# A change to a kernel

A Trainium2 kernel in raw Bass. Each change is traced through the code before it is run; then its result is given, and at the end why.

## The inputs

From the reference program:

~~~python
kernel_name = 'mk_adaln_ffn_d2_seqx_r4_6dad5e'
~~~

The reference program's inputs, by name, type and shape:

~~~text
x: float32 [8, 256, 1024]
itok_B_0_7: int32 [8]
itok_B_0_23: int32 [8]
L0_cond_W: float32 [1024, 1024]
L0_cond_Wr: float32 [8, 1024]
L0_cond_A: float32 [8, 16, 1024]
L0_cond_B: float32 [8, 1024, 16]
L0_ffn_route_w: float32 [8, 1024]
L0_ffn_A: float32 [8, 16, 1024]
L0_ffn_Bw: float32 [8, 1024, 16]
L1_cond_W: float32 [1024, 1024]
L1_cond_b: float32 [1024]
L1_cond_lora_As: float32 [32, 1024, 16]
L1_cond_lora_Bs: float32 [32, 16, 1024]
L1_ffn_W_base: float32 [1024, 1024]
L1_ffn_b_base: float32 [1024]
L1_ffn_W_router: float32 [8, 1024]
L1_ffn_A: float32 [8, 16, 1024]
L1_ffn_B: float32 [8, 1024, 16]
~~~

## The kernel

This version passes the check below. Parts that the changes do not touch are left out, as marked.

~~~python
from contextlib import ExitStack
import concourse.bass as bass
from concourse import mybir
P = 128
F32 = mybir.dt.float32
F32R = mybir.dt.float32r
U32 = mybir.dt.uint32
I32 = mybir.dt.int32
ALU = mybir.AluOpType
ACT = mybir.ActivationFunctionType
NB, TPB, K, E, R, D = 8, 2, 8, 8, 16, 1024
ER = E * R
RC = E + ER
MC = RC + D
ZC = R + RC
DW = 256
SW = (R + MC - DW) // 2
KH = K // 2
Y_OF = [(0, DW - ZC), (DW - ZC, SW), (DW - ZC + SW, SW)]
CHUNKS = [(0, DW - R), (DW - R, SW), (DW - R + SW, SW)]
def adaln_ffn(nc, xT, lang_ids, slot_ids, W0, R0, A0, B0, Bw, W1, b1, lora_As, lora_Bs, F0, F1, F2, b_base, B1, out):
    C0C = ER + E + RC
    LANG_BIAS = 5.0
    outf = out.rearrange("b s d -> (b s) d")
    fe_hi_dram = nc.dram_tensor("fe_hi_dram", (P + 1, MC), F32, kind="Internal").ap()
    fe_lo_dram = nc.dram_tensor("fe_lo_dram", (P + 1, MC), F32, kind="Internal").ap()
    ctx = ExitStack()
    with ctx:
        def sb(name, shape, dt=F32, where=None):
            return (where or ctx).enter_context(nc.sbuf_tensor(name, shape, dt))
        def twin(name, shape, where=None):
            with ExitStack() as landing:
                raw = sb(f"{name}_raw", shape, where=landing)
            return sb(name, shape, F32R, where), raw
        def sem(name):
            return ctx.enter_context(nc.semaphore(name))
        C0hi = sb("C0hi", [P, K, C0C], F32R)
        C0lo, C0raw = twin("C0lo", [P, K, C0C])
        with ExitStack() as adapters:
            b0hi, (b0lo, b0raw) = sb("b0hi", [P, D], F32R, adapters), twin("b0lo", [P, D], adapters)
        BwThi = sb("BwThi", [P, D], F32R)
        BwTlo, BwTraw = twin("BwTlo", [P, D])
        D0hi = sb("D0hi", [P, RC], F32R)
        D0lo = sb("D0lo", [P, RC], F32R)
        Ebuf = sb("Ebuf", [96, RC], F32R)
        asraw = sb("asraw", [P, K, R])
        ws_hi, ws = [sb("ws_hi0", [P, D], F32R)], [twin("ws_lo0", [P, D])]
        with ExitStack() as fold:
            ws_hi.append(sb("ws_hi1", [P, D], F32R, fold))
            ws.append(twin("ws_lo1", [P, D], fold))
        ws_lo = [t for t, _ in ws]
        ybuf = [sb(f"ybuf{i}", [P, D]) for i in range(2)]
        x_raw0 = sb("x_raw0", [P, 2 * D])
# ... lines 54 to 61 left out
        hs = sb("hs", [P, 96], F32R)
        hg, wh, wz = sb("hg", [P, ER]), sb("wh", [P, ER]), sb("wz", [P, ER])
        hgThi, hgTlo = sb("hgThi", [P, P], F32R), sb("hgTlo", [P, P], F32R)
        whThi, whTlo = sb("whThi", [P, 2 * P], F32R), sb("whTlo", [P, 2 * P], F32R)
        wzThi, wzTlo = sb("wzThi", [P, P], F32R), sb("wzTlo", [P, P], F32R)
        x_raw1 = sb("x_raw1", [P, 2 * D])
        def gate_tiles(n):
            return dict(lg=sb(f"lg{n}", [P, E]), mx=sb(f"mx{n}", [P, 8]), ix=sb(f"ix{n}", [P, 8], U32),
                        ixf=sb(f"ixf{n}", [P, 2]), ex=sb(f"ex{n}", [P, 1]), den=sb(f"den{n}", [P, 1]),
                        w=sb(f"w{n}", [P, 2]), ga=sb(f"ga{n}", [P, E]), gb=sb(f"gb{n}", [P, E]),
                        g=sb(f"g{n}", [P, E]))
        G0, G1, GT = gate_tiles("c"), gate_tiles("f"), gate_tiles("t")
        w1raw = x_raw1[:, D:2 * D]
        G, G_raw = [], []
        def right_factors(p):
            with ExitStack() as raw:
                G_raw.append(sb(f"G_raw{p}", [P, 7, 2, SW], where=raw))
            G.append(sb(f"G{p}", [P, 7, 2, SW], F32R))
# ... lines 80 to 90 left out
        with ExitStack() as first:
            R0T, R0raw = twin("R0T", [P, K, 2 * RC], first)
            R0Thi, R0Tlo, R0raw = R0T[:, :, 0:RC], R0T[:, :, RC:2 * RC], R0raw[:, :, RC:2 * RC]
            bs_hi_t, (bs_lo_t, bs_place) = sb("bs_hi_t", [P, D], F32R, first), twin("bs_lo_t", [P, D], first)
            with ExitStack() as landing:
# ... lines 96 to 112 left out
        slot_early = [sb(f"left{i}", [P, 2, KH * P], F32R) for i in (4, 5)]
        x_raw = [x_raw0, x_raw1]
        LX, LY = [slot_early[0], slot_late], [slot_u[1], slot_u[0]]
        LZ, LV = slot_early[1], slot_u[2]
        banks = ctx.enter_context(nc.psum_tensor("banks", [P, 8, 512], F32))
        p0, pt = banks[:, 3, :], banks[:, 4, :]
        zd = [banks[:, i, 0:DW] for i in (0, 7)]
        ca, cb, cd, ce = (banks[:, i, 0:SW] for i in (5, 1, 2, 6))
        x1w = banks[:, 0, :]
        pt_h1, pt_hg, pt_wz, pt_wh = (pt[:, P * i:P * (i + 1)] for i in range(4))
        ident_ready = sem("ident_ready")
        gp_step = sem("gp_step")
        memsets_done = sem("memsets_done")
        bias_step = sem("bias_step")
        ids_in, lang_in, bcol_in, bbase_in = sem("ids_in"), sem("lang_in"), sem("bcol_in"), sem("bbase_in")
        r0_in, r0_hi, r0_lo = sem("r0_in"), sem("r0_hi"), sem("r0_lo")
        w0_in, w0_hi, w0_lo = [sem(f"w0_in{i}") for i in range(K)], sem("w0_hi"), sem("w0_lo")
        wf_in, wf_hi, wf_lo = [sem(f"wf_in{i}") for i in range(5)], sem("wf_hi"), sem("wf_lo")
        b0_in, b0_hi, b0_lo = sem("b0_in"), sem("b0_hi"), sem("b0_lo")
# ... lines 132 to 137 left out
        c0_used = sem("c0_used")
        c0_half, c0_sum, c0_hi, c0_lo = sem("c0_half"), sem("c0_sum"), sem("c0_hi"), sem("c0_lo")
        d0w_done, d0w_hi, d0w_lo = sem("d0w_done"), sem("d0w_hi"), sem("d0w_lo")
        fe_done, fe_hi, fe_lo, fe_stored = sem("fe_done"), sem("fe_hi"), sem("fe_lo"), sem("fe_stored")
# ... lines 142 to 150 left out
        as_hi, as_lo = sem("as_hi"), sem("as_lo")
        xT_hi, xT_lo = sem("xT_hi"), sem("xT_lo")
        p0_done, h1_done = sem("p0_done"), sem("h1_done")
        g0_step, g1_step, top_step = sem("g0_step"), sem("g1_step"), sem("top_step")
        lg0_ready, lg1_ready, lgt_ready = (sem(n) for n in ("lg0_ready", "lg1_ready", "lgt_ready"))
        maxt_ready = sem("maxt_ready")
        max0_ready, max1_ready = sem("max0_ready"), sem("max1_ready")
        exp0_ready, exp1_ready = sem("exp0_ready"), sem("exp1_ready")
        hg_ready, thg_done, hgT_hi, hgT_lo = sem("hg_ready"), sem("thg_done"), sem("hgT_hi"), sem("hgT_lo")
        z0_done, wh_ready, twh_done = sem("z0_done"), sem("wh_ready"), sem("twh_done")
        whT_hi, whT_lo = sem("whT_hi"), sem("whT_lo")
        x1w_done, x1_sum = sem("x1w_done"), sem("x1_sum")
        m_ident, x2_in = sem("m_ident"), [sem(f"x2_in{i}") for i in range(2)]
        a_hi, a_lo = sem("a_hi"), sem("a_lo")
        s_raw, s_hi, s12_lo, s34_lo = sem("s_raw"), sem("s_hi"), sem("s12_lo"), sem("s34_lo")
        p_done, p1_kept, c_kept = sem("p_done"), sem("p1_kept"), sem("c_kept")
        hs_hi, hs_ready, ths_done, hsT_ready = sem("hs_hi"), sem("hs_ready"), sem("ths_done"), sem("hsT_ready")
        z1_done, wz_ready, twz_done = sem("z1_done"), sem("wz_ready"), sem("twz_done")
        wzT_hi, wzT_lo = sem("wzT_hi"), sem("wzT_lo")
# ... lines 170 to 172 left out
        def rows(t, k):
            return t[:, k * P:(k + 1) * P]
        def y_parts(o):
            parts = []
            for c, (y0, n) in enumerate(Y_OF):
                y, end = max(o * P, y0), min((o + 1) * P, y0 + n)
                if y < end:
                    parts.append((c, y - y0 + (RC if c == 0 else 0), y - o * P, end - y))
            return parts
        def split_of(hi, lo, k):
            return rows(hi, k), rows(lo, k)
        M_BANKS = [0, 5]
        M_ROWS = [p + par * KH for p in range(KH) for par in range(2)]
        LAST = K - 2
        def m_psum(par, c):
            n = CHUNKS[c][1]
            at = 512 - n if c == 0 else 0
            return banks[:, M_BANKS[par] + c, at:at + n]
        def m_count(s, c):
            if s < 2:
                return 2 * c + s + 1
            return 3 * s + c + 1 if s < LAST else 3 * LAST + 2 * c + s - LAST + 1
        B11, B21, B22, T1, T2, T3, T4 = range(7)
        def right(p, which):
            return G[p][:, which, 0, :], G[p][:, which, 1, :]
        def right_raw(p, which):
            return G_raw[p][:, which, 1, :]
        def direct(which, row):
            return Mdir[:, which, row, R:DW]
        def m_lo_at(s, step):
            return 7 * (s // 2) + 3 * (s % 2) + step if s < 4 else 11 + s
        def m_hi_at(s, step):
            return 3 * s + step if s < 4 else 9 + s
        BIAS_PARTS = [(0, 400, 0), (400, 400, 5), (800, MC - 800, 0)]
        def bias_psum(c):
            _, n, bank = BIAS_PARTS[c]
            return banks[:, bank, 0:n]
        C0_BANKS = [3, 5, 3, 5]
        d0w = banks[:, 7, 0:RC]
        def c0_sum_of(g):
            return C0raw[:, 2 * g:2 * g + 2, ER + E:C0C]
        def c0_pair(g, part):
            return banks[:, C0_BANKS[g]:C0_BANKS[g] + 2, part * RC:(part + 1) * RC]
        X1W_FIRST = [p0, pt, p0, pt]
        WF_PARTS = [(0, 0, 2), (0, 2, 4), (1, 0, 4), (0, 4, 8), (1, 4, 8)]
        def wf_part(i, t):
            s, k0, k1 = WF_PARTS[i]
            return t[s][:, k0 * P:k1 * P]
        ws_place = [raw for _, raw in ws]
        F_PARTS = [(0, 0, 2), (0, 2, 4), (0, 4, K), *((c, k, k + 2) for c in (1, 2) for k in range(0, K, 2))]
        def f_part(i, which):
            c, k0, k1 = F_PARTS[i]
            return Wb_of[c][which][:, k0:k1, :]
        def a0_part(t):
            return t[:, :, 0:RC]
        def by_batch(t):
            return t[:, :].rearrange("p (n k) -> p k n", k=K)
        def k_first(t):
            return t[:, :].rearrange("p (k n) -> p k n", k=K)
        def half_of(t, h):
            return t[:, h * KH * P:(h + 1) * KH * P]
        def raw_block(raw, i, j):
            return raw[:, i * D + j * KH * P:i * D + (j + 1) * KH * P]
        def left_of(turn):
            return dict(A11=LX[turn], A21=LY[turn], A12=LZ, A22=LV,
                        S1=LY[1 - turn], S2=LX[1 - turn], S3=LY[turn], S4=LX[turn])
        A_ORDER = [("A11", 0, 0, 2), ("A21", 1, 0, 4), ("A12", 0, 1, 5), ("A22", 1, 1, 3)]
        def dir_y(half):
            return zd[half][:, ZC:DW]
        def raw_quarter(raw, g):
            return raw[:, :].rearrange("p (half k c) -> p k half c", half=2, k=K)[:, 2 * g:2 * g + 2]
        def by_half(t):
            return t.rearrange("p (k half c) -> p k half c", k=2, half=2)
        def wait_earlier(eng, s, n):
            if not isinstance(n, int) or n > 0:
                eng.wait_ge(s, n)
        @block.sync
        def _(sp):
            def load(dst, src, s):
                return sp.dma_start(dst, src).then_inc(s, 16)
            def load_f(i):
                c, k0, k1 = F_PARTS[i]
                load(f_part(i, 2), (F0, F1, F2)[c][k0 // 2] if c else F0[:, k0:k1, :], f_raw_in[i])
            def load_wf(i):
                s, k0, k1 = WF_PARTS[i]
                load(wf_part(i, ws_place), W1[M_ROWS[s]][:, k0 * P:k1 * P], wf_in[i])
            def load_w1(s):
                load(w1raw, W1[M_ROWS[s]], w1_in)
            def load_w0(j):
                load(W0_HOME[j][2][:, :], W0[j], w0_in[j])
# ... lines 263 to 289 left out
            def store_fe(c):
                s = slice(CHUNKS[c][0], CHUNKS[c][0] + CHUNKS[c][1])
                sp.wait_ge(fe_hi, c + 1)
                sp.wait_ge(fe_lo, c + 1)
                sp.dma_start(fe_hi_dram[0:P, s], fe_keep[0][:, s].bitcast(F32)).then_inc(fe_stored, 16)
                sp.dma_start(fe_lo_dram[0:P, s], fe_keep[1][:, s].bitcast(F32)).then_inc(fe_stored, 16)
# ... lines 296 to 320 left out
            def load_e(b):
                for p, src in blocks:
                    sp.dma_start(Ebuf[p:p + R, :].bitcast(F32), src[bass.ds(b * R, R), 0:RC]).then_inc(e_in, 16)
            def load_fb(b):
                for p, src in blocks:
                    sp.dma_start(Fbuf[p:p + R, :].bitcast(F32), src[bass.ds(b * R, R), RC:MC]).then_inc(f_in, 16)
            def load_as(b, guard):
                slot = sp.value_load(ids[0:1, bass.ds(NB + b, 1)], min_val=0, max_val=lora_As.shape[0] - 1)
                src = lora_As[bass.ds(slot, 1), :, :].rearrange("s p (k r) -> p (s k) r", k=K)
                if guard:
                    sp.wait_ge(as_hi, b)
                    sp.wait_ge(as_lo, b)
                sp.dma_start(asraw[:, :, :], src).then_inc(as_in, 16)
            def load_x(b, half, raw):
                load(raw[:, half * D:(half + 1) * D], xT[bass.ds(b, 1), :, half * D:(half + 1) * D]
                     .rearrange("b p c -> p (b c)"), x_in[half])
# ... lines 337 to 347 left out
            for p, src in blocks[0:2]:
                sp.dma_start(Ebuf[p + R:p + R + 1, :].bitcast(F32), src[P:P + 1, 0:RC]).then_inc(e_in, 16)
            sp.wait_ge(m_done, m_count(LAST, 2))
            load(B1raw[:, :], B1, b1_in)
            sp.wait_ge(memsets_done, 3)
            load_fb(0)
            for p, src in blocks[0:2]:
                sp.dma_start(Fbuf[p + R:p + R + 1, :].bitcast(F32), src[P:P + 1, RC:MC]).then_inc(f_in, 16)
            def slot_dmas(b, turn, last, more_x):
                m = b * 2
                def store(half):
                    sp.dma_start(outf[bass.ds(m * P + half * P, P), :], ybuf[half][:, :]).then_inc(y_out[half], 16)
# ... lines 360 to 400 left out
        def _(gp):
# ... lines 402 to 414 left out
            def sub(out_, a, b):
                return gp.tensor_tensor(out_, a, b, ALU.subtract)
            def xT_lo_part(t, half, raw):
                for h in range(2):
                    gp.wait_ge(xT_hi, t * 2 + h - 1)
                    sub(half_of(xs[1], h), raw_block(raw, half, h), half_of(xs[0], h).bitcast(F32)).then_inc(xT_lo, 1)
            def s_lo_part(q, turn, n):
                left = left_of(turn)[("S3", "S4")[n]]
                gp.wait_ge(s_hi, q * 4 + 3 + n)
                sub(left[:, 1, :], raw_block(x_raw[turn], 1, n), left[:, 0, :].bitcast(F32)).then_inc(s34_lo, 1)
# ... lines 425 to 436 left out
            def slot(b, turn, has_a, has_n):
                a, n = b * 2 + 2, b * 2 + 4
                if has_a:
                    gp.wait_ge(hg_ready, a + 1)
                    xT_lo_part(a + 1, 1, x_raw[1 - turn])
                    gp.wait_ge(hg_ready, a + 2)
                s_lo_part(b, turn, 0)
                s_lo_part(b, turn, 1)
                if has_n:
                    gp.wait_ge(wh_ready, a + 2)
                    xT_lo_part(n, 0, x_raw[turn])
            slot(0, 0, True, True)
# ... lines 449 to 451 left out
            slot(NB - 3, 1, True, True)
            slot(NB - 2, 0, True, False)
            slot(NB - 1, 1, False, False)
        @block.scalar
        def _(act):
            def hi_half(done, nth, dst, src, ready):
                act.wait_ge(done, nth)
                act.activation(dst, src, ACT.Copy).then_inc(ready, 1)
            def f_split(i):
                hi_half(f_raw_in[i], 16, f_part(i, 0), f_part(i, 2), f_hi)
            def wf_split(i):
                hi_half(wf_in[i], 16, wf_part(i, ws_hi), wf_part(i, ws_place), wf_hi)
            def w0_split(j):
                hi, _, raw = W0_HOME[j]
                hi_half(w0_in[j], 16, hi[:, :], raw[:, :], w0_hi)
            def x_first(half):
                hi_half(x0_in[half], 16, xT_first[half][0][:, :], x_raw0[:, half * D:(half + 1) * D], xT_hi)
            def w1_split(s):
                hi_half(w1_in, 16 * (s - 1), ws_hi[s % 2][:, :], w1raw, w1_hi)
            def c0_half_part(g):
                hi_half(c0_used, 2 * g + 2, c0_sum_of(g), c0_pair(g, 1), c0_half)
            def c0_part(g):
                hi_half(c0_sum, g + 1, C0hi[:, 2 * g:2 * g + 2, ER + E:C0C], c0_sum_of(g), c0_hi)
            def xT_part(t, half, raw, landed, nth):
                if not isinstance(t, int) or t > 2:
                    act.wait_ge(p0_done, t)
                act.wait_ge(landed, nth)
                for h in range(2):
                    act.activation(half_of(xs[0], h), raw_block(raw, half, h), ACT.Copy).then_inc(xT_hi, 1)
            def exp0(t):
                act.wait_ge(max0_ready, t + 1)
                act.activation(G0["ex"][:, :], G0["mx"][:, 0:1], ACT.Exp, bias=G0["mx"][:, 1:2], scale=-1.0)\
                   .then_inc(exp0_ready, 1)
            def exp1(t):
                act.wait_ge(max1_ready, t + 1)
                act.activation(G1["ex"][:, :], G1["mx"][:, 0:1], ACT.Exp, bias=G1["mx"][:, 1:2], scale=-1.0)\
                   .then_inc(exp1_ready, 1)
            def hgT_part(t):
                wait_earlier(act, z0_done, t)
                hi_half(thg_done, t + 1, hgThi[:, :], pt_hg, hgT_hi)
            def whT_part(t, half):
                wait_earlier(act, x1w_done, (t - half) * 2)
                hi_half(twh_done, t + 1, whThi[:, half * P:(half + 1) * P], pt_wh, whT_hi)
            def a_part(q, turn, nth):
                name, i, j, free = A_ORDER[nth]
                wait_earlier(act, p_done, q * 7 - 7 + free if not isinstance(q, int) or q > 0 else 0)
                hi_half(x1_sum, q * 4 + (2 if nth < 2 else 4), left_of(turn)[name][:, 0, :],
                        raw_block(x_raw[turn], i, j), a_hi)
            def s_part(q, turn, nth):
                name = ("S1", "S2", "S3", "S4")[nth]
                if nth < 2:
                    wait_earlier(act, p_done, q * 7 - 1 + nth if not isinstance(q, int) or q > 0 else 0)
                elif nth == 2:
                    act.wait_ge(h1_done, q * 2 + 2)
                else:
                    act.wait_ge(p_done, q * 7 + 1)
                j = (1, 1, 0, 1)[nth]
                hi_half(s_raw, q * 4 + (1, 3, 2, 4)[nth], left_of(turn)[name][:, 0, :], raw_block(x_raw[turn], 1, j), s_hi)
            def keep_p1(b):
                act.wait_ge(p_done, b * 7 + 1)
                wait_earlier(act, y_out[0], b * 16)
                y0, n = Y_OF[1]
                act.activation(ybuf[0][:, y0:y0 + n], ca, ACT.Copy).then_inc(p1_kept, 1)
            def y_direct(b, half, nth=None):
                act.wait_ge(lora_done, b * 6 + (nth or 3 * half + 1))
                wait_earlier(act, y_out[half], b * 16)
                y0, n = Y_OF[0]
                act.activation(ybuf[half][:, y0:y0 + n], dir_y(half), ACT.Copy).then_inc(y_act, 1)
            def y_c11(b):
                act.wait_ge(p_done, b * 7 + 5)
                act.wait_ge(c_kept, b * 3 + 3)
                y0, n = Y_OF[1]
                act.activation(ybuf[0][:, y0:y0 + n], ca, ACT.Copy).then_inc(y_act, 1)
            def hsT_part(t, half):
                wait_earlier(act, lora_done, t * 3 - 3 if not isinstance(t, int) or t > 1 else 0)
                hi_half(ths_done, t + 1, hsT[half][:, :], pt_h1[0:96, :], hsT_ready)
            def wzT_part(t):
                wait_earlier(act, lora_done, t * 3)
                hi_half(twz_done, t + 1, wzThi[:, :], pt_wz, wzT_hi)
            def as_part(b):
                act.wait_ge(as_in, b * 16 + 16)
                wait_earlier(act, h1_done, b * 2)
                act.activation(Mdir[:, 0, :, 0:R], asraw[:, :, :], ACT.Copy).then_inc(as_hi, 1)
            def keep_fe(c):
                c0, n = CHUNKS[c]
                act.wait_ge(fe_done, c + 1)
                act.activation(fe_keep[0][:, c0:c0 + n], m_psum(0, c), ACT.Copy, scale=2.0).then_inc(fe_hi, 1)
            def keep(out_, src, ready):
                act.activation(out_, src, ACT.Copy).then_inc(ready, 1)
# ... lines 541 to 575 left out
            act.wait_ge(d0w_done, 1)
            act.activation(D0hi[:, :], d0w, ACT.Copy, scale=2.0).then_inc(d0w_hi, 1)
            w0_split(3)
            c0_half_part(0)
# ... lines 580 to 592 left out
            c0_part(3)
            w1_split(3)
            x_first(1)
            hi_half(bw_in, 16, BwThi[:, :], BwTraw[:, :], bw_hi)
            exp0(0)
            hgT_part(0)
            for s in range(2, LAST):
                par, row, p = s % 2, M_ROWS[s], s // 2
                if s == 3:
                    whT_part(0, 0)
                    exp0(1)
                    hgT_part(1)
                if s == 4:
                    whT_part(1, 1)
                act.wait_ge(m_done, m_count(s, 2))
                w1_split(s + 2)
                act.wait_ge(m_ident, s + 1)
                keep(direct(0, row), m_psum(par, 0), m_hi)
                if p == 2:
                    keep(m_raw[:, 2 * par, :], m_psum(par, 1), m_kept)
                    keep(m_raw[:, 2 * par + 1, :], m_psum(par, 2), m_kept)
                elif par == 0:
                    keep(right(p, B11)[0], m_psum(par, 1), m_hi)
# ... lines 616 to 658 left out
            def slot(b, turn, has_a, has_n):
# ... lines 660 to 667 left out
                    if isinstance(b, int) and b == 0:
                        xT_part(a + 1, 1, x_raw[1 - turn], x2_in[1], 16)
                    else:
                        xT_part(a + 1, 1, x_raw[1 - turn], x_in[1], b * 16)
                    hgT_part(a)
                if isinstance(b, int) and b == 0:
                    act.wait_ge(b1_in, 16)
                    act.activation(B1Thi[:, :], B1raw[:, :], ACT.Copy, scale=2.0).then_inc(b1_hi, 1)
                s_part(b, turn, 2)
                hsT_part(m, 0)
                hsT_part(m + 1, 1)
                if has_a:
                    whT_part(a, 0)
                exp1(m)
                keep_p1(b)
                s_part(b, turn, 3)
                exp1(m + 1)
                wzT_part(m)
                if has_a:
                    exp0(a + 1)
                    hgT_part(a + 1)
                if has_n:
                    xT_part(n, 0, x_raw[turn], x_in[0], b * 16 + 16)
                y_direct(b, 0)
                wzT_part(m + 1)
                if has_a:
                    whT_part(a + 1, 1)
                    as_part(b + 1)
                    a_part(q, 1 - turn, 0)
                    a_part(q, 1 - turn, 1)
                y_c11(b)
                if has_a:
                    a_part(q, 1 - turn, 2)
# ... lines 701 to 708 left out
            slot(NB - 3, 1, True, True)
            slot(NB - 2, 0, True, False)
            slot(NB - 1, 1, False, False)
        @block.vector
        def _(dve):
            def lo(out_, src, hi, scale=1.0):
                return dve.scalar_tensor_tensor(out=out_, in0=src, scalar=scale, in1=hi.bitcast(F32),
                                                op0=ALU.mult, op1=ALU.subtract)
            def lo_in(hi_ready, nth, low, raw, hi, ready, scale=1.0):
                dve.wait_ge(hi_ready, nth)
                lo(low, raw, hi, scale).then_inc(ready, 1)
            def f_split(i):
                lo_in(f_hi, i + 1, f_part(i, 1), f_part(i, 2), f_part(i, 0), f_lo)
            def wf_split(i):
                lo_in(wf_hi, i + 1, wf_part(i, ws_lo), wf_part(i, ws_place), wf_part(i, ws_hi), wf_lo)
            def w0_split(j):
                hi, low, raw = W0_HOME[j]
                lo_in(w0_hi, j + 1, low[:, :], raw[:, :], hi[:, :], w0_lo)
            def x_first(half):
                dve.wait_ge(xT_hi, half + 1)
                lo(xT_first[half][1][:, :], x_raw0[:, half * D:(half + 1) * D], xT_first[half][0][:, :]).then_inc(xT_lo, 1)
            def w1_split(s):
                dve.wait_ge(w1_hi, s - 1)
                lo(ws_lo[s % 2][:, :], w1raw, ws_hi[s % 2][:, :]).then_inc(w1_lo, 1)
# ... lines 733 to 737 left out
            def c0_add(g):
                dve.wait_ge(c0_half, g + 1)
                dve.tensor_tensor(c0_sum_of(g), c0_pair(g, 0), c0_sum_of(g), ALU.add).then_inc(c0_sum, 1)
            def c0_part(g):
                k = slice(2 * g, 2 * g + 2)
                lo_in(c0_hi, g + 1, C0lo[:, k, ER + E:C0C], c0_sum_of(g), C0hi[:, k, ER + E:C0C], c0_lo)
            def language_bias():
                dve.wait_ge(lang_in, 16)
                dve.tensor_copy(langf[:, :], lang[:, :]).then_inc(bias_step, 1)
                dve.wait_ge(bias_step, 3)
                dve.wait_ge(gp_step, 2)
                for b in range(NB):
                    dve.tensor_scalar(bias[:, b * E:(b + 1) * E], iota[:, :], langf[:, b:b + 1], LANG_BIAS,
                                      ALU.is_equal, ALU.mult).then_inc(bias_step, 1)
                dve.wait_ge(bias_step, 3 + NB)
            G_STEPS = 8
            def iota_there():
                dve.wait_ge(gp_step, 2)
            def spread(out_, h, g):
                return dve.tensor_tensor(out_.rearrange("p (e r) -> p e r", e=E), h.rearrange("p (e r) -> p e r", e=E),
                                         g[:, :].unsqueeze(2).broadcast_to([P, E, R]), ALU.mult)
            def gates0(t, b, meanwhile=None):
                dve.wait_ge(p0_done, t + 1)
                dve.tensor_tensor(G0["lg"][:, :], p0[:, ER:ER + E], bias[:, bass.ds(b * E, E)], ALU.add).then_inc(lg0_ready, 1)
                iota_there()
                dve.wait_ge(lg0_ready, t + 1)
                gates_from(G0, G0["lg"][:, :], t, g0_step, max0_ready, exp0_ready, meanwhile)
                wait_earlier(dve, thg_done, t)
                spread(hg[:, :], p0[:, 0:ER], G0["g"]).then_inc(hg_ready, 1)
            def gates_from(G, logits, t, step, max_ready, exp_ready, meanwhile=None):
                def at(n):
                    dve.wait_ge(step, t * G_STEPS + n)
                dve.max(G["mx"][:, :], logits).then_inc(max_ready, 1)
                iota_there()
                dve.wait_ge(max_ready, t + 1)
                dve.max_index(G["ix"][:, :], G["mx"][:, :], logits).then_inc(step, 1)
                at(1)
                dve.tensor_copy(G["ixf"][:, :], G["ix"][:, 0:2]).then_inc(step, 1)
                if meanwhile:
                    meanwhile()
                dve.wait_ge(exp_ready, t + 1)
                dve.tensor_scalar(G["den"][:, :], G["ex"][:, :], 1.0, None, ALU.add).then_inc(step, 1)
                at(3)
                dve.reciprocal(G["w"][:, 0:1], G["den"][:, :]).then_inc(step, 1)
                at(4)
                dve.tensor_tensor(G["w"][:, 1:2], G["ex"][:, :], G["w"][:, 0:1], ALU.mult).then_inc(step, 1)
                dve.tensor_scalar(G["ga"][:, :], iota[:, :], G["ixf"][:, 0:1], G["w"][:, 0:1],
                                  ALU.is_equal, ALU.mult).then_inc(step, 1)
                at(5)
                dve.tensor_scalar(G["gb"][:, :], iota[:, :], G["ixf"][:, 1:2], G["w"][:, 1:2],
                                  ALU.is_equal, ALU.mult).then_inc(step, 1)
                at(7)
                dve.tensor_tensor(G["g"][:, :], G["ga"][:, :], G["gb"][:, :], ALU.add).then_inc(step, 1)
                at(8)
            def gates1(t, half, meanwhile):
                dve.wait_ge(z1_done, t + 1)
                dve.tensor_copy(G1["lg"][:, :], zd[half][:, R:R + E]).then_inc(lg1_ready, 1)
                iota_there()
                dve.wait_ge(lg1_ready, t + 1)
                gates_from(G1, G1["lg"][:, :], t, g1_step, max1_ready, exp1_ready, meanwhile)
                wait_earlier(dve, twz_done, t)
                spread(wz[:, :], zd[half][:, R + E:ZC], G1["g"]).then_inc(wz_ready, 1)
            def top1(t):
                TOP = 3
                def at(n):
                    dve.wait_ge(top_step, t * TOP + n)
                z = ER + E
                dve.wait_ge(z0_done, t + 1)
                dve.tensor_copy(GT["lg"][:, :], p0[:, z:z + E]).then_inc(lgt_ready, 1)
                iota_there()
                dve.wait_ge(lgt_ready, t + 1)
                dve.max(GT["mx"][:, :], GT["lg"][:, :]).then_inc(maxt_ready, 1)
                iota_there()
                dve.wait_ge(maxt_ready, t + 1)
                dve.max_index(GT["ix"][:, :], GT["mx"][:, :], GT["lg"][:, :]).then_inc(top_step, 1)
                at(1)
                dve.tensor_copy(GT["ixf"][:, :], GT["ix"][:, 0:2]).then_inc(top_step, 1)
                at(2)
                dve.tensor_scalar(GT["g"][:, :], iota[:, :], GT["ixf"][:, 0:1], GT["mx"][:, 0:1],
                                  ALU.is_equal, ALU.mult).then_inc(top_step, 1)
                at(3)
                wait_earlier(dve, twh_done, t)
                spread(wh[:, :], p0[:, z + E:C0C], GT["g"]).then_inc(wh_ready, 1)
            def hgT_part(t):
                dve.wait_ge(hgT_hi, t + 1)
                lo(hgTlo[:, :], pt_hg, hgThi[:, :]).then_inc(hgT_lo, 1)
            def whT_part(t, half):
                dve.wait_ge(whT_hi, t + 1)
                s = slice(half * P, (half + 1) * P)
                lo(whTlo[:, s], pt_wh, whThi[:, s]).then_inc(whT_lo, 1)
            def wzT_part(t):
                dve.wait_ge(wzT_hi, t + 1)
                lo(wzTlo[:, :], pt_wz, wzThi[:, :]).then_inc(wzT_lo, 1)
            def x1_add(q, g, raw, bank=x1w):
                dve.wait_ge(x1w_done, q * 4 + g + 1)
                dve.tensor_tensor(raw_quarter(raw, g), by_half(bank), raw_quarter(raw, g), ALU.add).then_inc(x1_sum, 1)
            def a_part(q, turn, nth, place=None):
                name, i, j, _ = A_ORDER[nth]
                left = left_of(turn)[name]
                dve.wait_ge(a_hi, q * 4 + (nth if place is None else place) + 1)
                lo(left[:, 1, :], raw_block(x_raw[turn], i, j), left[:, 0, :]).then_inc(a_lo, 1)
            def s_part(q, turn, nth):
                left = left_of(turn)[("S1", "S2")[nth]]
                dve.wait_ge(s_hi, q * 4 + nth + 1)
                lo(left[:, 1, :], raw_block(x_raw[turn], 1, 1), left[:, 0, :]).then_inc(s12_lo, 1)
            def s_sums(q, turn, nths):
                raw = x_raw[turn]
                A11r, A12r, A21r, A22r = (raw_block(raw, i, j) for i in range(2) for j in range(2))
                for nth in nths:
                    if nth == 0:
                        dve.wait_ge(a_lo, q * 4 + 4)
                        dve.tensor_tensor(A22r, A21r, A22r, ALU.add).then_inc(s_raw, 1)
                    elif nth == 1:
                        dve.tensor_tensor(A21r, A11r, A21r, ALU.subtract).then_inc(s_raw, 1)
# ... lines 852 to 857 left out
            def add_y(tile, part, bank, base, ready):
                y0, n = Y_OF[part]
                return dve.tensor_tensor(ybuf[tile][:, y0:y0 + n], bank, base, ALU.add).then_inc(ready, 1)
            def p1_of():
                y0, n = Y_OF[1]
                return ybuf[0][:, y0:y0 + n]
            def keep_p16(b):
                dve.wait_ge(p_done, b * 7 + 2)
                dve.wait_ge(p1_kept, b + 1)
                wait_earlier(dve, y_out[0], b * 16)
                add_y(0, 2, cb, p1_of(), c_kept)
            def keep_p15(b):
                dve.wait_ge(p_done, b * 7 + 4)
                wait_earlier(dve, y_out[1], b * 16)
                add_y(1, 2, cd, p1_of(), c_kept)
            def keep_p167(b):
                dve.wait_ge(p_done, b * 7 + 6)
                add_y(1, 1, cb, p1_of(), c_kept)
            def y_c21(b):
                dve.wait_ge(lora_done, b * 6 + (5 if b < NB - 1 else 4))
                dve.wait_ge(c_kept, b * 3 + 3)
                y0, n = Y_OF[1]
                add_y(1, 1, ce, ybuf[1][:, y0:y0 + n], y_dve)
            def y_c22(b):
                dve.wait_ge(lora_done, b * 6 + (6 if b < NB - 1 else 5))
                if b < NB - 1:
                    dve.wait_ge(y_act, b * 3 + 3)
                y0, n = Y_OF[2]
                add_y(1, 2, cb, ybuf[1][:, y0:y0 + n], y_dve)
            def y_c12(b):
                dve.wait_ge(p_done, b * 7 + 7)
                if b < NB - 1:
                    dve.wait_ge(y_act, b * 3 + 2)
                y0, n = Y_OF[2]
                add_y(0, 2, cd, ybuf[0][:, y0:y0 + n], y_dve)
            def hs_part(t, half):
                dve.wait_ge(h1_done, t + 1)
                wait_earlier(dve, ths_done, t)
                dve.tensor_copy(hs[:, 0:64].rearrange("p (b c) -> p b c", b=2)[:, :, 0:R],
                                zd[half][:, 0:R].unsqueeze(1).broadcast_to([P, 2, R])).then_inc(hs_hi, 1)
                dve.wait_ge(hs_hi, t + 1)
                lo(hs[:, 64:64 + R], zd[half][:, 0:R], hs[:, 0:R]).then_inc(hs_ready, 1)
            def as_part(b):
                dve.wait_ge(as_hi, b + 1)
                lo(Mdir[:, 1, :, 0:R], asraw[:, :, :], Mdir[:, 0, :, 0:R]).then_inc(as_lo, 1)
            def keep_fe(c):
                c0, n = CHUNKS[c]
                dve.wait_ge(fe_hi, c + 1)
                lo(fe_keep[1][:, c0:c0 + n], m_psum(0, c), fe_keep[0][:, c0:c0 + n], 2.0).then_inc(fe_lo, 1)
            def b_times(first, last):
                for nth in range(first, last):
                    k, n = nth // 2, nth % 2
                    for c, (c0, w) in enumerate(CHUNKS):
                        dve.wait_ge(acc_step, 3 * nth + c - 1 if nth else 1)
                        dve.scalar_tensor_tensor(out=b_acc[:, c0:c0 + w], in0=Wb_of[c][n][:, k, :].bitcast(F32),
                                                 scalar=bcol[:, k:k + 1], in1=b_acc[:, c0:c0 + w],
                                                 op0=ALU.mult, op1=ALU.add).then_inc(acc_step, 1)
            def add_ident(s):
                par, row = s % 2, M_ROWS[s]
                parts = y_parts(row)
                dve.wait_ge(m_done, m_count(s, parts[-1][0]))
                for c, at, o0, n in parts:
                    diag = m_psum(par, c)[:, at:at + n]
                    ins = dve.tensor_tensor(diag, diag, ident[:, o0:o0 + n], ALU.add)
                ins.then_inc(m_ident, 1)
            def sub(out_, a, b, ready):
                return dve.tensor_tensor(out_, a, b, ALU.subtract).then_inc(ready, 1)
            def lo_right(p, which, src, ready=None):
                hi, low = right(p, which)
                ins = lo(low, src, hi)
                if ready:
                    ins.then_inc(ready, 1)
            def fold_rows(s):
                par, row, p = s % 2, M_ROWS[s], s // 2
                add_ident(s)
                if s > 1:
                    w1_split(s + 2)
                dve.wait_ge(m_hi, m_hi_at(s, 1))
                lo(direct(1, row), m_psum(par, 0), direct(0, row)).then_inc(m_lo, 1)
                if p < 2 and par == 0:
                    dve.wait_ge(m_hi, m_hi_at(s, 2))
                    lo_right(p, B11, m_psum(par, 1), m_lo)
                    dve.wait_ge(m_hi, m_hi_at(s, 3))
                    sub(right_raw(p, T1), right_raw(p, T3), m_psum(par, 1), m_lo)
                elif p < 2:
                    dve.wait_ge(m_hi, m_hi_at(s, 3))
                    sub(right_raw(p, T3), m_psum(par, 2), right_raw(p, T3), m_lo)
                    sub(right_raw(p, T2), m_psum(par, 2), right_raw(p, T1), m_lo)
                    lo_right(p, B21, m_psum(par, 1))
                    lo_right(p, B22, m_psum(par, 2))
                    dve.wait_ge(m_lo, m_lo_at(s, 3))
                    sub(right_raw(p, T4), m_psum(par, 1), right_raw(p, T2), m_lo)
                    for nth, which in enumerate((T1, T3, T2, T4)):
                        dve.wait_ge(g_hi, 4 * p + nth + 1)
                        lo_right(p, which, right_raw(p, which), g_lo)
# ... lines 953 to 976 left out
            dve.wait_ge(d0w_hi, 1)
            lo(D0lo[:, :], d0w, D0hi[:, :], 2.0).then_inc(d0w_lo, 1)
            w0_split(3)
            c0_add(0)
            c0_part(0)
            w0_split(4)
            w0_split(5)
            w1_split(2)
            c0_add(1)
            w0_split(6)
            c0_part(1)
            w0_split(7)
            x_first(0)
            c0_add(2)
            c0_part(2)
            c0_add(3)
            c0_part(3)
            w1_split(3)
            x_first(1)
            lo_in(bw_hi, 1, BwTlo[:, :], BwTraw[:, :], BwThi[:, :], bw_lo)
            gates0(0, 0)
            dve.wait_ge(bcol_in, 16)
            dve.wait_ge(bbase_in, 16)
            b_times(0, 1)
            hgT_part(0)
            b_times(1, 4)
            top1(0)
            fold_rows(2)
            whT_part(0, 0)
            gates0(1, 0)
            b_times(4, 5)
            hgT_part(1)
            b_times(5, 8)
            top1(1)
            fold_rows(3)
            whT_part(1, 1)
            b_times(8, 11)
            for g in range(2):
                x1_add(0, g, x_raw0, X1W_FIRST[g])
            fold_rows(4)
            for g in range(2, 4):
                x1_add(0, g, x_raw0, X1W_FIRST[g])
            b_times(11, 2 * K)
            fold_rows(5)
            for s in (LAST, K - 1):
                dve.wait_ge(m_hi, m_hi_at(s, 1))
                lo(direct(1, M_ROWS[s]), m_psum(s % 2, 0), direct(0, M_ROWS[s])).then_inc(m_lo, 1)
            as_part(0)
            for c, (c0, n, _) in enumerate(BIAS_PARTS):
                if c == 2:
                    a_part(0, 0, 0, 0)
                    add_ident(LAST)
# ... lines 1029 to 1056 left out
            def first_sums():
                s_part(0, 0, 0)
                s_sums(0, 0, (2,))
            def lo_last(factors):
                for which in factors:
                    dve.wait_ge(g3_hi, {T1: 5, T3: 6, T2: 7, T4: 8}[which])
                    lo_right(3, which, right_raw(3, which), g3_lo)
# ... lines 1064 to 1125 left out
            slot(NB - 3, 1, True, True)
            slot(NB - 2, 0, True, False)
            slot(NB - 1, 1, False, False)
        @block.tensor
        def _(pe):
            def three(out_, l, r, start, stop, **kw):
                pe.matmul(out_, l[0], r[0], start=start, stop=False, **kw)
                pe.matmul(out_, l[0], r[1], start=False, stop=False, **kw)
                return pe.matmul(out_, l[1], r[0], start=False, stop=stop, **kw)
            def small0(t, left, landed):
                pe.wait_ge(xT_lo, landed)
                for k in range(K):
                    ins = three(p0[:, 0:C0C], left(k), (C0hi[:, k, :], C0lo[:, k, :]),
                                k == 0, k == K - 1, skip_group_check=True)
                ins.then_inc(p0_done, 1)
            def turn_small(s, nth, dst, src, done):
                pe.wait_ge(s, nth)
                pe.transpose(dst, src, ident[:, :]).then_inc(done, 1)
            def add_lora0(t):
                pe.wait_ge(hgT_lo, t + 1)
                three(p0[:, ER + E:C0C], (hgThi[:, :], hgTlo[:, :]), (D0hi[:, :], D0lo[:, :]), False, True,
                      skip_group_check=True).then_inc(z0_done, 1)
            def ffn0(q, g, bank):
                for n in range(2):
                    ins = three(bank[:, n * 2 * P:(n + 1) * 2 * P], split_of(BwThi, BwTlo, 2 * g + n),
                                (whThi[:, :], whTlo[:, :]), n == 0, n == 1, skip_group_check=True)
                ins.then_inc(x1w_done, 1)
            def first_tile(t):
                return lambda k: (rows(xT_first[t][0], k), rows(xT_first[t][1], k))
            def m_steps(par, c, k0, k1):
                for k in range(k0, k1):
                    ins = three(m_psum(par, c), split_of(ws_hi[par], ws_lo[par], k),
                                (Wb_of[c][0][:, k, :], Wb_of[c][1][:, k, :]), k == 0, k == K - 1)
                if k1 == K:
                    ins.then_inc(m_done, 1)
            def m_chunk(par, c):
                m_steps(par, c, 0, K)
# ... lines 1163 to 1185 left out
            for c in range(3):
                if c == 1:
                    pe.wait_ge(m_lo, m_lo_at(0, 3))
                for k in range(K):
                    ins = three(m_psum(0, c), split_of(bs_hi_t, bs_lo_t, k),
                                (Wb_of[c][0][:, k, :], Wb_of[c][1][:, k, :]), k == 0, k == K - 1)
                ins.then_inc(fe_done, 1)
# ... lines 1193 to 1198 left out
            for k in range(K):
                pe.wait_ge(w0_lo, k + 1)
                if k in (4, 6):
                    pe.wait_ge(c0_sum, k // 2 - 1)
                for j in range(K):
                    for n, w in enumerate(split_of(W0_HOME[k][0], W0_HOME[k][1], j)):
# ... lines 1205 to 1227 left out
            for s in range(4, LAST):
# ... lines 1229 to 1233 left out
                if s == 5:
                    for g in range(2, 4):
                        pe.wait_ge(x1_sum, g - 1)
                        ffn0(0, g, X1W_FIRST[g])
                pe.wait_ge(m_lo, m_lo_at(s - 2, 3 + s % 2))
# ... lines 1239 to 1254 left out
            def bias_part(c):
                c0, n, _ = BIAS_PARTS[c]
                pe.matmul(bias_psum(c), ones[:, :], b_acc[:, c0:c0 + n], start=True, stop=True).then_inc(bias_done, 1)
# ... lines 1258 to 1267 left out
            def main_tile(k):
                return rows(xs[0], k), rows(xs[1], k)
            def slot(b, turn, has_a, has_n, first=False):
                m, a, n, q = b * 2, b * 2 + 2, b * 2 + 4, b + 1
                left = left_of(turn)
                PRODUCTS = [("A11", B11, ca, True), ("S2", T2, cb, True), ("A22", T4, ce, True), ("S1", T1, cd, True),
# ... lines 1274 to 1331 left out
                def lora(t, half, part):
                    y0, w = Y_OF[part]
                    y, s = ((dir_y(0), ca, cd), (dir_y(1), ce, cb))[half][part], slice(y0, y0 + w)
                    three(y, (wzThi[:, :], wzTlo[:, :]), (B1Thi[:, s], B1Tlo[:, s]), False, False,
                          skip_group_check=True)
                    pe.matmul(y, hsT[half][:, :], Fbuf[:, s], start=False, stop=True, skip_group_check=True)\
                      .then_inc(lora_done, 1)
                def turn_hs(t):
                    pe.wait_ge(hs_ready, t + 1)
                    pe.transpose(pt_h1[0:96, :], hs[:, :].bitcast(F32), ident[:, :]).then_inc(ths_done, 1)
                def adapter(t, half):
                    pe.wait_ge(hsT_ready, t + 1)
                    pe.wait_ge(e_in, b * 48 + 48 + 32)
                    pe.matmul(zd[half][:, R:ZC], hsT[half][:, :], Ebuf[:, :], start=False, stop=True,
                              skip_group_check=True).then_inc(z1_done, 1)
                if has_a:
                    small0(a, main_tile, a * 2)
# ... lines 1349 to 1394 left out
                if has_a:
                    pe.wait_ge(whT_lo, a + 2)
                    pe.wait_ge(y_act, b * 3 + 1)
                    for g in range(4):
                        if g:
                            pe.wait_ge(x1_sum, q * 4 + g)
                        ffn0(q, g, x1w)
                        main_to((42, 43, 44, 44)[g] if first else (39, 40, 42, 43)[g])
# ... lines 1403 to 1419 left out
_INS = ['x', 'itok_B_0_7', 'itok_B_0_23', 'L0_cond_W', 'L0_cond_Wr', 'L0_cond_A', 'L0_cond_B', 'L0_ffn_route_w',
        'L0_ffn_A', 'L0_ffn_Bw', 'L1_cond_W', 'L1_cond_b', 'L1_cond_lora_As', 'L1_cond_lora_Bs', 'L1_ffn_W_base',
        'L1_ffn_b_base', 'L1_ffn_W_router', 'L1_ffn_A', 'L1_ffn_B']
def kernel(**inputs):
# ... lines 1424 to 1429 left out
    def by_c(t):
        return t.reshape(t.shape[0], K, P).transpose(2, 1, 0)
    def by_er(t):
        return t.transpose(0, 2, 1).reshape(ER, D)
# ... lines 1434 to 1453 left out
    for name, t in laid.items():
        a = _np.ascontiguousarray(t)
        arrays[f"in_{name}_dram"] = a
        args.append(nc.dram_tensor(f"in_{name}_dram", a.shape, _mybir.dt.from_np(a.dtype), kind="ExternalInput").ap())
    out = nc.dram_tensor("out_dram", x.shape, F32, kind="ExternalOutput").ap()
# ... lines 1459 to 1462 left out
~~~

## The check

Each version is built for the chip and then run in the instruction-level simulator with its race detector on. The run must end, and the outputs must be finite and agree with the reference within bounds. A version can fail by a data race, a semaphore race, a deadlock, NaN or inf, wrong values, a read of memory that it has not written, or a refusal by the build. The simulator fills memory that was never written with NaN and refuses most reads of bytes that still belong to an earlier tile. The race detector takes semaphore waits and drains, with what follows from them, as order. Queue order serves between TensorE's matmuls and transposes, except in the row-tile case below; on another engine it does not order a compute instruction's write after an earlier compute instruction's read, whatever the distance. It also counts as data races, when nothing orders them, two engines on one PSUM bank and 32-partition quadrant, reads included; two matmuls from different row tiles of one tiling mode into one bank and quadrant; and two Pool instructions in which different Q7 cores both read or both write the same 16 partitions, the cores being counted from each operand's start partition. A wait on an engine's compute instruction covers its earlier compute instructions. Most reads of SBUF or PSUM bytes last written under another tensor's name are refused, padding included.

## Change 1, to the kernel above

~~~diff
--- before.py
+++ after.py
@@ -40,8 +40,9 @@
             b0hi, (b0lo, b0raw) = sb("b0hi", [P, D], F32R, adapters), twin("b0lo", [P, D], adapters)
         BwThi = sb("BwThi", [P, D], F32R)
         BwTlo, BwTraw = twin("BwTlo", [P, D])
-        D0hi = sb("D0hi", [P, RC], F32R)
-        D0lo = sb("D0lo", [P, RC], F32R)
+        D0T = sb("D0T", [P, 2 * RC], F32R)
+        D0hi, D0lo = D0T[:, 0:RC], D0T[:, RC:2 * RC]
+        z_sum = sb("z_sum", [P, RC])
         Ebuf = sb("Ebuf", [96, RC], F32R)
         asraw = sb("asraw", [P, K, R])
         ws_hi, ws = [sb("ws_hi0", [P, D], F32R)], [twin("ws_lo0", [P, D])]
@@ -119,6 +120,7 @@
         zd = [banks[:, i, 0:DW] for i in (0, 7)]
         ca, cb, cd, ce = (banks[:, i, 0:SW] for i in (5, 1, 2, 6))
         x1w = banks[:, 0, :]
+        z_lo = p0[:, C0C:C0C + RC]
         pt_h1, pt_hg, pt_wz, pt_wh = (pt[:, P * i:P * (i + 1)] for i in range(4))
         ident_ready = sem("ident_ready")
         gp_step = sem("gp_step")
@@ -157,6 +159,7 @@
         max0_ready, max1_ready = sem("max0_ready"), sem("max1_ready")
         exp0_ready, exp1_ready = sem("exp0_ready"), sem("exp1_ready")
         hg_ready, thg_done, hgT_hi, hgT_lo = sem("hg_ready"), sem("thg_done"), sem("hgT_hi"), sem("hgT_lo")
+        z_rest, z_clear = sem("z_rest"), sem("z_clear")
         z0_done, wh_ready, twh_done = sem("z0_done"), sem("wh_ready"), sem("twh_done")
         whT_hi, whT_lo = sem("whT_hi"), sem("whT_lo")
         x1w_done, x1_sum = sem("x1w_done"), sem("x1_sum")
@@ -489,6 +492,9 @@
             def hgT_part(t):
                 wait_earlier(act, z0_done, t)
                 hi_half(thg_done, t + 1, hgThi[:, :], pt_hg, hgT_hi)
+            def z_part(t):
+                wait_earlier(act, wh_ready, t)
+                hi_half(z0_done, t + 1, z_sum[:, :], z_lo, z_rest)
             def whT_part(t, half):
                 wait_earlier(act, x1w_done, (t - half) * 2)
                 hi_half(twh_done, t + 1, whThi[:, half * P:(half + 1) * P], pt_wh, whT_hi)
@@ -599,10 +605,12 @@
             for s in range(2, LAST):
                 par, row, p = s % 2, M_ROWS[s], s // 2
                 if s == 3:
+                    z_part(0)
                     whT_part(0, 0)
                     exp0(1)
                     hgT_part(1)
                 if s == 4:
+                    z_part(1)
                     whT_part(1, 1)
                 act.wait_ge(m_done, m_count(s, 2))
                 w1_split(s + 2)
@@ -674,6 +682,8 @@
                     act.wait_ge(b1_in, 16)
                     act.activation(B1Thi[:, :], B1raw[:, :], ACT.Copy, scale=2.0).then_inc(b1_hi, 1)
                 s_part(b, turn, 2)
+                if has_a:
+                    z_part(a)
                 hsT_part(m, 0)
                 hsT_part(m + 1, 1)
                 if has_a:
@@ -688,6 +698,8 @@
                     hgT_part(a + 1)
                 if has_n:
                     xT_part(n, 0, x_raw[turn], x_in[0], b * 16 + 16)
+                if has_a:
+                    z_part(a + 1)
                 y_direct(b, 0)
                 wzT_part(m + 1)
                 if has_a:
@@ -797,19 +809,22 @@
                 gates_from(G1, G1["lg"][:, :], t, g1_step, max1_ready, exp1_ready, meanwhile)
                 wait_earlier(dve, twz_done, t)
                 spread(wz[:, :], zd[half][:, R + E:ZC], G1["g"]).then_inc(wz_ready, 1)
-            def top1(t):
+            def clear_z():
+                dve.memset(z_lo, 0.0).then_inc(z_clear, 1)
+            def top1(t, clear=True):
                 TOP = 3
                 def at(n):
                     dve.wait_ge(top_step, t * TOP + n)
-                z = ER + E
-                dve.wait_ge(z0_done, t + 1)
-                dve.tensor_copy(GT["lg"][:, :], p0[:, z:z + E]).then_inc(lgt_ready, 1)
+                dve.wait_ge(z_rest, t + 1)
+                dve.tensor_tensor(z_sum[:, :], p0[:, ER + E:C0C], z_sum[:, :], ALU.add).then_inc(lgt_ready, 1)
+                if clear:
+                    clear_z()
                 iota_there()
                 dve.wait_ge(lgt_ready, t + 1)
-                dve.max(GT["mx"][:, :], GT["lg"][:, :]).then_inc(maxt_ready, 1)
+                dve.max(GT["mx"][:, :], z_sum[:, 0:E]).then_inc(maxt_ready, 1)
                 iota_there()
                 dve.wait_ge(maxt_ready, t + 1)
-                dve.max_index(GT["ix"][:, :], GT["mx"][:, :], GT["lg"][:, :]).then_inc(top_step, 1)
+                dve.max_index(GT["ix"][:, :], GT["mx"][:, :], z_sum[:, 0:E]).then_inc(top_step, 1)
                 at(1)
                 dve.tensor_copy(GT["ixf"][:, :], GT["ix"][:, 0:2]).then_inc(top_step, 1)
                 at(2)
@@ -817,7 +832,7 @@
                                   ALU.is_equal, ALU.mult).then_inc(top_step, 1)
                 at(3)
                 wait_earlier(dve, twh_done, t)
-                spread(wh[:, :], p0[:, z + E:C0C], GT["g"]).then_inc(wh_ready, 1)
+                spread(wh[:, :], z_sum[:, E:RC], GT["g"]).then_inc(wh_ready, 1)
             def hgT_part(t):
                 dve.wait_ge(hgT_hi, t + 1)
                 lo(hgTlo[:, :], pt_hg, hgThi[:, :]).then_inc(hgT_lo, 1)
@@ -994,6 +1009,8 @@
             w1_split(3)
             x_first(1)
             lo_in(bw_hi, 1, BwTlo[:, :], BwTraw[:, :], BwThi[:, :], bw_lo)
+            dve.wait_ge(c0_sum, 4)
+            clear_z()
             gates0(0, 0)
             dve.wait_ge(bcol_in, 16)
             dve.wait_ge(bbase_in, 16)
@@ -1007,7 +1024,7 @@
             b_times(4, 5)
             hgT_part(1)
             b_times(5, 8)
-            top1(1)
+            top1(1, clear=False)
             fold_rows(3)
             whT_part(1, 1)
             b_times(8, 11)
@@ -1016,6 +1033,9 @@
             fold_rows(4)
             for g in range(2, 4):
                 x1_add(0, g, x_raw0, X1W_FIRST[g])
+                if g == 2:
+                    dve.wait_ge(x1_sum, 3)
+                    clear_z()
             b_times(11, 2 * K)
             fold_rows(5)
             for s in (LAST, K - 1):
@@ -1143,8 +1163,10 @@
                 pe.transpose(dst, src, ident[:, :]).then_inc(done, 1)
             def add_lora0(t):
                 pe.wait_ge(hgT_lo, t + 1)
-                three(p0[:, ER + E:C0C], (hgThi[:, :], hgTlo[:, :]), (D0hi[:, :], D0lo[:, :]), False, True,
-                      skip_group_check=True).then_inc(z0_done, 1)
+                pe.wait_ge(z_clear, t + 1)
+                pe.matmul(p0[:, ER + E:C0C + RC], hgThi[:, :], D0T[:, :], start=False, stop=False, skip_group_check=True)
+                pe.matmul(p0[:, ER + E:C0C], hgTlo[:, :], D0hi, start=False, stop=True, skip_group_check=True)\
+                  .then_inc(z0_done, 1)
             def ffn0(q, g, bank):
                 for n in range(2):
                     ins = three(bank[:, n * 2 * P:(n + 1) * 2 * P], split_of(BwThi, BwTlo, 2 * g + n),
~~~

### Trace

1. The diff, hunk by hunk.
 - D0hi and D0lo become two halves of `D0T` [P, 272], F32R; `z_sum` [P, 136] F32 is new in SBUF.
 - `z_lo = p0[:, C0C:C0C + RC]`, a view of bank 3.
 - Semaphores `z_rest` and `z_clear` are new.
 - ACT gains `z_part(t)`: waits on `wh_ready` and `z0_done`, reads z_lo, writes z_sum, increments z_rest.
 - ACT calls it at s == 3, at s == 4, and at two places in `slot`.
 - DVE gains `clear_z`; `top1` waits on z_rest instead of z0_done, adds into z_sum, optionally clears, and reads z_sum for the maxima and `spread`.
 - DVE calls `clear_z` before `gates0(0, 0)` and after `x1_add` g == 2; `top1(1, clear=False)`.
 - PE: `add_lora0` waits on z_clear and issues two matmuls instead of three.

2. Shapes. E = 8, ER = 128, RC = 136, C0C = 272. z_lo covers columns 272 to 407 of bank 3, inside 512. The wide matmul writes columns 136 to 407, which is 272 columns, the same as D0T. That is one bank and fp32 output. The products kept are hi·hi and lo·hi in 136:272 and hi·lo in 272:408, so the sum of both parts is the former `three`. Arithmetic agrees. D0hi is now an AP and `D0hi[:, :]` on it remains a legal slice. D0hi and D0lo are still written by `act.activation(D0hi[:, :], d0w, ...)` and `lo(D0lo[:, :], ...)`, which fill both halves of D0T before use.

3. Do the written-bits make the z_lo columns add to stale values? `small0` has start at k == 0. The Trainium skill's PSUM page says such a matmul clears the bits of the whole 2 KiB bank over the quadrants written, so columns 272:408 are clear and the later start=False matmul overwrites there. Columns 136:272 were written by small0, so they accumulate. With the memset in place either behaviour gives the right sum. Values close on that rule.

4. z_clear counts. Clears in DVE order: the one before gates0(0) gives 1, `top1(0)` gives 2, `top1(1, clear=False)` none, the one after x1_add g == 2 gives 3, then `top1(2)` gives 4. `add_lora0(t)` waits t + 1: tile 0 needs 1, tile 1 needs 2, tile 2 needs 3, tile 3 needs 4. The counts fit, and the last tile's extra clear is harmless. Skipping the clear at tile 1 is consistent with `X1W_FIRST` using p0 for g = 0 and g = 2 next.

5. z_sum reuse. z_part(t) waits `wh_ready` t, whose incrementing instruction is the preceding tile's `spread`, the last reader of z_sum. The in-place `tensor_tensor` waits `z_rest` t + 1, then `lgt_ready` guards the max. The final `spread` follows `at(3)`. PSUM supplies just one input of that add (p0), z_sum being SBUF, so the operands are legal. ACT reads of bank 3 in z_part follow z0_done and precede the DVE read by z_rest. No race is found here.

6. Is the first clear_z ordered with PE's writes of bank 3? The printed lines are:
 `dve.wait_ge(c0_sum, 4)`, `clear_z()`, then `gates0(0, 0)`, whose first line is `dve.wait_ge(p0_done, t + 1)`.
 c0_sum 4 orders the memset after DVE's own reads of bank 3 (`C0_BANKS = [3, 5, 3, 5]`). `small0(0)` writes bank 3 on PE. Only add_lora0 waits on z_clear, and nothing else between the memset and the p0_done wait increments anything, so small0(0) cannot be ordered after the memset. The DVE waits printed just before (bw_hi, xT_hi, w1_hi, c0_hi) show none that follows p0_done. The PE lines around small0(0), 1205 to 1227, and the SP load guards are left out. A bank 3 conflict between DVE and PE is therefore likely, though part of its evidence is unseen.

7. Does moving top1's wait from PE's z0_done to ACT's z_rest create a cycle in the set-up part? DVE order is:
 `b_times(1, 4)`, `top1(0)`, `fold_rows(2)`.
 `top1(0)` now begins with `dve.wait_ge(z_rest, t + 1)`, which is z_rest ≥ 1. Only `z_part` increments z_rest, on ACT.

8. ACT order for the same stretch, by hand. `exp0(0)`, `hgT_part(0)`, then `for s in range(2, LAST)` with LAST = K - 2 = 6.
 - s = 2: neither `if s == 3` nor `if s == 4` applies. ACT waits `m_done` at m_count(2, 2) = 9, does `w1_split(4)`, then `act.wait_ge(m_ident, s + 1)`, which is m_ident ≥ 3.
 - s = 3: only here does `z_part(0)` stand, at the top.
 So z_rest reaches 1 only after ACT has passed m_ident ≥ 3.

9. Who raises m_ident to 3? `add_ident(s)` ends in `ins.then_inc(m_ident, 1)`, one increment for each s, and the wait s + 1 in the loop matches s = 0, 1, 2. The third is `add_ident(2)`, the first call inside `fold_rows(2)`. On DVE that call follows `top1(0)`. Could an earlier hidden DVE line supply the third? Lines 953 to 976 precede the C0 work; row 2's ACT wait exists so the diagonal is added before `keep(right(p, B11)[0], m_psum(par, 1), m_hi)`. Row 2 is folded by the printed `fold_rows(2)`, so only s = 0 and s = 1 can come before it.

10. The cycle closes: DVE in top1(0) waits for z_rest 1, ACT cannot reach z_part(0) until m_ident 3, and m_ident 3 comes from DVE after top1(0). Queues run in order on both engines, so no schedule escapes. In the kernel before the change, top1(0) waited z0_done from PE's add_lora0(0), which needs hgT_lo 1; ACT and DVE supply that before their loops, so that wait was free of ACT's loop.

11. Tile 1 has the same form. `top1(1)` needs z_rest 2 from `z_part(1)` at s == 4, while ACT at s = 3 waits m_ident ≥ 4 from `fold_rows(3)`, which stands after `top1(1)`. That is a second cycle, behind the first.

12. In the steady slots, `z_part(a)` follows `s_part(b, turn, 2)` and precedes `hsT_part(m, 0)`. The DVE and PE slot bodies are left out, so their order against top1 cannot be followed. Nothing there matters if the prologue never ends.

13. Weighing. The deadlock of steps 7 to 10 rests wholly on printed lines and holds on every schedule. The bank 3 conflict of step 6 is probable and lies earlier in program order, but part of its ordering is in left-out lines. The forecast is that the run stops with DVE in top1(0) on z_rest and ACT at s = 2 on m_ident; a reported data race on bank 3 is the main alternative.

Verdict before the run: it deadlocks (chance of passing: 2 in 100).

### Result

The version failed with a data race.

~~~text
PsumBankConflict: PSUM bank conflict (core 0): DVE WRITE(banks) and the earlier PE WRITE(banks) both use PSUM bank 3, partitions 0-31, and nothing orders them: the earlier instruction is PE instruction #416 and engine DVE is only synchronized with PE instructions through #368.
Prior Instruction I-3905 :  PE Matmult out=[dt.float32@banks_set+1536:[[4096, 128], [1, 272]]] in=[dt.float32r@C0hi_set+1904:[[2176, 128], [1, 272]], dt.float32r@bs_lo_t_set+896:[[1024, 128], [1, 128]]] start_tensor_calc=False stop_tensor_calc=True tile_size=(128, 128) tile_position=(0, 0)  update:S[p0_done]++1
Current Instruction I-1684 : DVE Memset wait:S[c0_sum]>=4 out=[dt.float32@banks_set+1808:[[4096, 128], [1, 136]]] mode=Const constant=0  update:S[z_clear]++1
~~~

## Trying a fix

Step 6 found it: the current instruction is the first `clear_z`, waiting only `c0_sum` 4; the earlier one is PE #416, `small0(0)`'s last matmul, updating `p0_done`. DVE is synchronized through #368. The memset needs `p0_done` 1. The deadlocks of steps 7 to 11 also need mending.

~~~diff
--- before.py
+++ after.py
@@ -603,13 +603,13 @@
             exp0(0)
             hgT_part(0)
+            z_part(0)
             for s in range(2, LAST):
                 par, row, p = s % 2, M_ROWS[s], s // 2
                 if s == 3:
-                    z_part(0)
                     whT_part(0, 0)
                     exp0(1)
                     hgT_part(1)
+                    z_part(1)
                 if s == 4:
-                    z_part(1)
                     whT_part(1, 1)
                 act.wait_ge(m_done, m_count(s, 2))
@@ -1011,4 +1011,5 @@
             lo_in(bw_hi, 1, BwTlo[:, :], BwTraw[:, :], BwThi[:, :], bw_lo)
             dve.wait_ge(c0_sum, 4)
+            dve.wait_ge(p0_done, 1)
             clear_z()
             gates0(0, 0)
~~~

The memset now follows `small0(0)`, and `add_lora0(0)` still waits for `z_clear` 1. `z_part(0)` runs before the `m_ident` 3 wait and `z_part(1)` before the `m_ident` 4 wait, so `top1` is released in time. No count changes. The main risk is a cycle or an unordered bank 3 access in the slots, whose DVE and PE bodies are left out around `z_part(a)` and `z_part(a + 1)`. Chance of passing: 66 in 100.

The patched version passed the check.

The run confirms the patched version as a whole; it was not run on a chip. It cures both faults: the memset follows `small0(0)`, and `z_part(0)` and `z_part(1)` precede ACT's waits for `m_ident` 3 and 4. No run tested either hunk alone. "The memset needs `p0_done` 1" is too narrow: clearing before `small0(0)`, with PE ordered after it, would serve.

## Why change 1 failed

The deciding rule is the check's: two engines on one bank and quadrant need an order, even where they share no bytes. Before the change DVE had no write to bank 3 here. Its C0 reads lay before `small0(0)`, and its next read followed the `p0_done` wait in `gates0(0, 0)`.

The second fault is settled by queue order: a wait cannot be met by an increment that stands behind it through a cycle of queues. Before the change `top1(0)` waited for PE's `z0_done`, which needed nothing from behind ACT's `m_ident` wait.

A chip can be harmed by the race. The Trainium skill's PSUM page reports error 1004 for overlapping TensorE and VectorE writes, disjoint columns included (one host). Not run here.

The trace in hindsight. Step 6 held the cause, and step 13 ranked it second: "The bank 3 conflict of step 6 is probable". Printed lines settle one half of the order. Between `clear_z()` and `dve.wait_ge(p0_done, t + 1)` DVE increments only `z_clear`, and `small0` does not wait for it. Had `small0(0)` needed anything later from DVE, `gates0(0, 0)` could not have finished in any version.

For the other half, the printed ACT lines up to `hi_half(bw_in, 16, BwThi[:, :], BwTraw[:, :], bw_hi)` show no wait on `p0_done`. Some ACT lines and the SP load guards are left out, so the message settles this half: DVE was synchronized with PE only through #368, and `small0(0)` ends at #416. The race is also met first: the memset stands before `gates0(0, 0)`, and `top1(0)` comes later. Step 13 assumed the cycle on `z_rest` would be the first report. Step 9 also calls s = 2 "row 2", but `M_ROWS[2]` is 1; its count of `m_ident` goes by s and is not affected.

The cycle of steps 7 to 10 follows from the printed code but was not seen in a run, since the check stopped earlier. The patched version does not have it: `z_part(0)` stands before the loop and `z_part(1)` at s = 3, after `hgT_part(1)` and before that trip's `m_ident` wait. Its pass also shows that the slot calls of step 12 close no cycle.

To carry over. When a memset is added to unused columns of a PSUM bank, look for an ordering chain between it and every other engine's access to that bank and quadrant; each such access must be ordered either before it or after it. Rank a conflict in earlier code above a deadlock that the queues reach later.
